# A change to a kernel

A Trainium2 kernel in raw Bass. Each change is traced through the code before it is run; then its result is given, and at the end why.

## The inputs

From the reference program:

~~~python
kernel_name = 'mk_xattn_ffn_d2_seqx_r4_6bf1f6'
~~~

The reference program's inputs, by name, type and shape:

~~~text
x: float32 [16, 128, 512]
ctx_2048: float32 [16, 128, 512]
L0_xattn_Wi: float32 [1536, 16]
L0_xattn_bi: float32 [16]
L0_xattn_Wf: float32 [1536, 16]
L0_xattn_bf: float32 [16]
L0_xattn_ln_scale: float32 [512]
L0_ffn_rms_weight: float32 [512]
L0_ffn_router_w: float32 [512, 8]
L0_ffn_w_gate: float32 [8, 512, 256]
L0_ffn_w_up: float32 [8, 512, 256]
L0_ffn_w_down: float32 [8, 256, 512]
L0_ffn_sw_gate: float32 [512, 256]
L0_ffn_sw_up: float32 [512, 256]
L0_ffn_sw_down: float32 [256, 512]
L1_xattn_q_w: float32 [512, 2048]
L1_xattn_q_b: float32 [2048]
L1_xattn_k_w: float32 [512, 2048]
L1_xattn_k_b: float32 [2048]
L1_xattn_v_w: float32 [512, 2048]
L1_xattn_v_b: float32 [2048]
L1_xattn_ki_w: float32 [512, 2048]
L1_xattn_ki_b: float32 [2048]
L1_xattn_vi_w: float32 [512, 2048]
L1_xattn_vi_b: float32 [2048]
L1_xattn_o_w: float32 [2048, 512]
L1_xattn_o_b: float32 [512]
L1_xattn_nq_s: float32 [2048]
L1_xattn_nkt_s: float32 [2048]
L1_xattn_nki_s: float32 [2048]
L1_ffn_weight: float32 [512, 512]
L1_ffn_bias: float32 [512]
~~~

## The kernel

This version passes the check below. Parts that the changes do not touch are left out, as marked.

~~~python
from contextlib import ExitStack
import numpy as np
import concourse.bass as bass
from concourse import mybir
F32 = mybir.dt.float32
F32R = mybir.dt.float32r
BF16 = mybir.dt.bfloat16
U32 = mybir.dt.uint32
ALU = mybir.AluOpType
ACT = mybir.ActivationFunctionType
AX = mybir.AxisListType.X
P = 128
B, S, D = 16, 128, 512
# ... lines 14 to 50 left out
class Phase:
# ... lines 52 to 71 left out
    def hold(self, eng, sem):
        eng.sem_inc(sem, 1)
# ... lines 74 to 77 left out
def three_passes(nc, out, lead_l, trail_l, lead_r, trail_r, first, last):
    nc.tensor.matmul(out, lead_l, lead_r, start=first, stop=False)
    nc.tensor.matmul(out, lead_l, trail_r, start=False, stop=False)
    return nc.tensor.matmul(out, trail_l, lead_r, start=False, stop=last)
class RowStats:
# ... lines 83 to 98 left out
    def root(self, act):
        act.wait_ge(self.aggregated, 1)
        self.nc.scalar.activation(self.K.rstd[:], self.K.mv[:, :, 1], ACT.Sqrt, bias=self.K.eps5[:, 0:1]
# ... lines 102 to 120 left out
def values_and_gates(nc, K, M, A, E1, x_split, lead, trail, keep, a, v_dram, tail_dram, split_dram, xn_dram, ct_dram, g_dram):
    with Phase(nc, "values") as ph:
# ... lines 123 to 146 left out
        bias = sb("bias", [64, 1])
# ... lines 148 to 162 left out
        product, even_done, odd_done = sem("product"), sem("even_done"), sem("odd_done")
# ... lines 164 to 174 left out
        ps = K.ps
# ... lines 176 to 178 left out
        def _(sp):
# ... lines 180 to 203 left out
            sp.dma_start(bias[0:H0, :], a["L0_xattn_bi"].rearrange("(h a) -> h a", a=1)).then_inc(gates_loaded, 16)
            sp.dma_start(bias[32:32 + H0, :], a["L0_xattn_bf"].rearrange("(h a) -> h a", a=1)).then_inc(gates_loaded, 16)
# ... lines 206 to 214 left out
            for u in range(UNITS):
# ... lines 216 to 233 left out
                if u in AHEAD_AT:
                    if u == AHEAD_AT[0]:
                        sp.wait_ge(x_product, (G - 1) * C + 1)
                        sp.wait_ge(split_stored, 2 * G * 16)
                        sp.wait_ge(product, OPENS[-2])
# ... lines 239 to 278 left out
        def _(pool):
            own = Own(pool, own_pool)
            nc.gpsimd.memset(w_gate[:], 0.0)
            nc.gpsimd.memset(bias[:], 0.0).then_inc(cleared, 1)
# ... lines 283 to 286 left out
            for q in range(1, QUADS):
                pool.wait_ge(raw_loaded, 16 * q)
                if q > 1:
                    pool.wait_ge(product, OPENS[q - 1])
# ... lines 291 to 302 left out
        def _(act):
            def turn_lead(t):
                g, c = divmod(t, C)
                act.wait_ge(turned, t + 1)
                nc.scalar.activation(lead[:, g, c], ps[:, bank(t), :], ACT.Copy).then_inc(lead_done, 1)
            def turn_plain(t):
                g, c = divmod(t, C)
# ... lines 310 to 315 left out
            def keep_even(u):
                room(act, u)
                act.wait_ge(product, u + 1)
# ... lines 319 to 334 left out
            for u in range(GB, UNITS):
# ... lines 336 to 347 left out
                for g in range(G):
# ... lines 349 to 360 left out
                    if at == 5:
# ... lines 362 to 375 left out
                        nc.scalar.activation(fa, fa, ACT.Ln, bias=1.0).then_inc(sp_done, 1)
# ... lines 377 to 389 left out
        def _(dve):
            own = Own(dve, own_dve)
            def turn_trail(t):
                g, c = divmod(t, C)
# ... lines 394 to 414 left out
            def open_gates(g):
# ... lines 416 to 418 left out
                nc.vector.scalar_tensor_tensor(irow[:], ps[0:32, 6, :], bias[0:32, :], part[0:32, :], ALU.add, ALU.add)
                nc.vector.scalar_tensor_tensor(part[32:64, :], ps[32:64, 6, :], bias[32:64, :], part[32:64, :], ALU.add,
# ... lines 421 to 438 left out
            def keep_odd(u):
                room(dve, u)
                dve.wait_ge(product, u + 1)
# ... lines 442 to 488 left out
        def _(pe):
            def turn(t):
                g, c = divmod(t, C)
# ... lines 492 to 500 left out
            def unit(u):
# ... lines 502 to 512 left out
                ins.then_inc(product, 1)
            def first_chunk(c):
                pe.wait_ge(trail_done, c + 1)
                pe.wait_ge(wt_done, c + 1)
                for u in range(GB):
# ... lines 518 to 520 left out
                    if c == C - 1:
                        ins.then_inc(product, 1)
# ... lines 523 to 591 left out
def heads_and_keys(nc, K, M, A, E1, tail_dram, tail_w, tail_v, ctx_dram, ln_scale, xn_dram, ct_dram, g_dram, split_dram, b_dram, k_dram, rk):
    PER = H0
# ... lines 594 to 601 left out
    with Phase(nc, "heads") as ph:
# ... lines 603 to 620 left out
        key = sb("key", [P, 2, N])
        ksq = sb("ksq", [P, 2, N])
        kbias = sb("kbias", [P, H1])
# ... lines 624 to 633 left out
        key_stored = [sem("key_stored0"), sem("key_stored1")]
        kbias_loaded = sem("kbias_loaded")
        product, key_done, ksq_done, total_done = sem("product"), sem("key_done"), sem("ksq_done"), sem("total_done")
# ... lines 637 to 639 left out
        held_act, held_pool, held_sp = sem("held_act"), sem("held_pool"), sem("held_sp")
        def after(g, n):
            if n < PER:
                return g, n
            return ((g + 1) % G if isinstance(g, int) else within(nc, (g + 1) & (G - 1), G - 1)), n - PER
        def half(g):
            return g % 2 if isinstance(g, int) else within(nc, g & 1, 1)
        def raw_heads(g):
            return hraw[:, bass.ds(half(g), 1)].rearrange("p a b h e -> p (a b h) e")
        def lagging(g, n, step):
            q, m = divmod(n, PER)
            if not isinstance(g, int) or 0 <= (g + q) * PER + m < UNITS:
                step(g + q, m)
        def keys_at(g, n, off, step, first):
            if first and n + off < PER:
                if n + off in OPENING:
                    step(g, OPENING.index(n + off))
            else:
                lagging(g, n + off - LAG, step)
        def unit_number(g, m):
            return g * PER + m
        def from_unit(g, m, least):
            return not isinstance(g, int) or unit_number(g, m) >= least
# ... lines 663 to 668 left out
        ps = K.ps
        @block.sync
        def _(sp):
# ... lines 672 to 681 left out
            sp.dma_start(kbias[:], b_dram.rearrange("(h p) -> p h", p=P), allow_slow_non_contiguous=True
                         ).then_inc(kbias_loaded, 16)
            sp.dma_start(lnb[:], ln_scale.partition_broadcast(P)).then_inc(loaded_w, 16)
            def next_raw(g, m):
                if m % 2:
                    sp.wait_ge(wt_done, unit_number(g, m) + 1)
                    ph.hold(sp, held_sp)
                    A.load_raw(sp, (m // 2 + 2) % (PER // 2))
            def body(g, first, last=False):
                for n in range(PER):
                    if n % 2 == 0:
                        k = n // 2
                        sp.wait_ge(dec_done, g * PER + n + 2)
                        ph.hold(sp, held_sp)
                        load_g(g if k < PAIRS - 4 else after(g, PER)[0], (k + 4) % PAIRS)
                    if n % 4 == 2:
                        c = n // 4
                        sp.wait_ge(qk, g * PER + n + 6)
                        ph.hold(sp, held_sp)
                        load_q(g if c == 0 else after(g, PER)[0], (c + 3) % C)
                        load_kT(after(g, PER)[0], (c + 1) % C) if c < C - 1 else None
                    if n == 0:
                        if first:
# ... lines 705 to 707 left out
                    if first and n == 1:
                        sp.wait_ge(ctx1_done, 1)
                    if first and 1 <= n <= GB:
# ... lines 711 to 715 left out
                    if n == LAG:
                        if not first:
                            sp.wait_ge(product, g * PER)
                            ph.hold(sp, held_sp)
                        sp.wait_ge(split_loaded, (g + 1) * 2 * C * 16)
                        ph.hold(sp, held_sp)
                    if n >= LAG and not last:
                        A.load_split(sp, after(g, PER)[0], n - LAG)
                    if n == LAG and last:
# ... lines 725 to 732 left out
                    keys_at(g, n, 1, next_raw, first)
# ... lines 734 to 739 left out
            for m in range(PER - LAG + 1, PER):
                if unit_number(G - 1, m) + 3 < UNITS:
# ... lines 742 to 761 left out
        def _(pool):
# ... lines 763 to 766 left out
            def mask(g, n):
                h = n % PER
                pool.wait_ge(g_ring[h // 2 % 4], (g * (PAIRS // 4) + n // 8 + 1) * 16)
                ph.hold(pool, held_pool)
# ... lines 771 to 783 left out
            def scale(g, b):
                if b == 0:
                    pool.wait_ge(fac_done, g + 1)
                    ph.hold(pool, held_pool)
# ... lines 788 to 791 left out
            def weigh(g, b):
                if b == 0:
                    pool.wait_ge(norm_done, FIRST + g + 1)
                    ph.hold(pool, held_pool)
# ... lines 796 to 799 left out
            def add(g, b):
                if b == 0:
                    pool.wait_ge(scale_done, g + 1)
                    ph.hold(pool, held_pool)
                xg = K.x[:, bass.ds(g * GB + b, 1), :].rearrange("p a d -> p (a d)")
                ins = nc.gpsimd.tensor_tensor(xg, xg, piece(sq, b).rearrange("p h e -> p (h e)"), ALU.add)
                if b == GB - 1:
                    ins.then_inc(res_done, 1)
            def body(g, first):
                for n in range(PER):
                    mask(g, n + AHEAD)
                    at = n - (9 if first else 5)
                    if g + 1 < G and 0 <= at < 3:
                        for b in ((0,), (1, 2), (3,))[at]:
                            value(g + 1, g + 1, b)
                    if not first:
                        for at, step in ((8, scale), (10, weigh), (12, add)):
                            if at <= n < at + 2:
                                step(g - 1, 2 * (n - at))
                                step(g - 1, 2 * (n - at) + 1)
            for n in range(2):
                mask(0, n)
            for b in range(GB):
                value(0, 0, b)
            for n in range(2, AHEAD):
                mask(0, n)
            pool.wait_ge(loaded_w, 16)
            body(0, True)
            for g in range(1, G):
                body(g, False)
            pool.wait_ge(E1.loaded, 48)
            pool.wait_ge(product, (G - 1) * PER)
            parts = [slice(k * 512, (k + 1) * 512) for k in range(2 * C * F // 512)]
            for k, cols in enumerate(parts):
                nc.gpsimd.tensor_scalar(E1.gate_up[0][:, cols], E1.raw[:, cols], 1.0, None, ALU.mult).then_inc(cut_lead, 1)
                if k:
                    prev = parts[k - 1]
                    pool.wait_ge(cut_lead, k)
                    nc.gpsimd.tensor_tensor(E1.gate_up[1][:, prev], E1.raw[:, prev], E1.gate_up[0][:, prev].bitcast(F32),
                                            ALU.subtract).then_inc(cut_trail, 1)
            pool.wait_ge(cut_lead, len(parts))
            nc.gpsimd.tensor_tensor(E1.gate_up[1][:, parts[-1]], E1.raw[:, parts[-1]],
                                    E1.gate_up[0][:, parts[-1]].bitcast(F32), ALU.subtract).then_inc(cut_trail, 1)
            pool.wait_ge(cut_trail, len(parts))
            Phase.clear_over(nc)
        @block.scalar
        def _(act):
            nc.scalar.activation(K.scrap[:], K.ones[:, 0:1], ACT.Exp)
            def exp(g, n, first):
                act.wait_ge(masked, g * PER + n + 1)
                if not (first and n < 2):
                    act.wait_ge(c_done, g * PER + n - 1)
                ph.hold(act, held_act)
                g1, h = after(g, n)
                for b in range(GB):
                    ins = nc.scalar.activation(dec[:, n % 2, b], gmax[:, h // 2 % 4, h % 2 * N + b * S:h % 2 * N + (b + 1) * S],
                                               ACT.Exp, scale=-1.0,
                                               bias=M.nat[:, 0, bass.ds(g1, 1), b, h:h + 1].rearrange("p a h -> p (a h)"))
                ins.then_inc(dec_done, 1)
            def quad(g, c):
                act.wait_ge(quad_turned, g * QUADS + c + 1)
                if c == 0 and g:
                    act.wait_ge(norm_done, FIRST + g - 1)
                nc.scalar.activation(hraw[:, half(g), :, 4 * c:4 * c + 4, :].rearrange("p b j e -> p b (j e)"),
                                     ps[:, 1, :].rearrange("p (b w) -> p b w", b=GB), ACT.Copy).then_inc(h_done, 1)
            def row_sums(g):
                act.wait_ge(h_done, (g + 1) * QUADS)
                nc.scalar.activation(small[:, 0], raw_heads(g)[:, :, LAST_E], ACT.Abs).then_inc(abs_done, 1)
            def square(g, part):
                if part == 0:
                    act.wait_ge(centred, g + 1)
                    act.wait_ge(res_done, FIRST + g)
                    ph.hold(act, held_act)
                rows = slice(part * 2 * H0, (part + 1) * 2 * H0)
                nc.scalar.activation(sq[:, rows], raw_heads(g)[:, rows, :], ACT.Square).then_inc(sq_done, 1)
            def deviation(g):
                act.wait_ge(var_done, g + 1)
                nc.scalar.activation(small[:, 4], small[:, 3], ACT.Sqrt, bias=K.eps6[:, 0:1]).then_inc(std_done, 1)
            def weight_lead(g, m):
                if from_unit(g, m, 2):
                    act.wait_ge(product, unit_number(g, m) - 1)
                ph.hold(act, held_act)
                A.weight_lead(act, m, g * (PER // 4) + m // 4)
            def keep_key(g, m):
                u = unit_number(g, m)
                if isinstance(g, int) and u == 0:
# ... lines 886 to 896 stand in the diff
                                     ).then_inc(ksq_done, 1)
                act.wait_ge(key_done, u + 1)
                ph.hold(act, held_act)
                act.dma_start(k_dram[m, :, bass.ds(g * N, N)], key[:, m % 2, :]).then_inc(key_stored[m % 2], 16)
            def body(g, first):
                for n in range(PER):
                    if n % 4 == 0:
                        if n:
                            quad(g, n // 4 - 1)
                        elif not first:
                            quad(g - 1, QUADS - 1)
                    keys_at(g, n, 1, weight_lead, first)
                    exp(g, n + 2, first)
                    keys_at(g, n, -1, keep_key, first)
                    if not first:
                        if n == 1:
                            row_sums(g - 1)
                        if n == 4 or n == 5:
                            square(g - 1, n - 4)
                        if n == 7:
                            deviation(g - 1)
            exp(0, 0, True)
            exp(0, 1, True)
            body(0, True)
            for g in range(1, G):
                body(g, False)
            last = G - 1
            quad(last, QUADS - 1)
            row_sums(last)
            for m in range(PER - LAG, PER + 1):
                if m + 1 < PER:
                    weight_lead(last, m + 1)
                keep_key(last, m - 1)
                if m == PER - LAG + 3:
                    square(last, 0)
                    square(last, 1)
                if m == PER - LAG + 6:
                    deviation(last)
                    act.wait_ge(early_agg, 1)
                    nc.scalar.activation(K.rstd[:, 0:EARLY], K.mv[:, 0:EARLY, 1], ACT.Sqrt, bias=K.eps5[:, 0:1]
                                         ).then_inc(early_root, 1)
                if m == PER:
                    act.wait_ge(early_ms, 1)
                    nc.scalar.activation(msq[:], msq[:], ACT.Sqrt, bias=K.eps6[:, 0:1]).then_inc(early_rms, 1)
            def keep_tail(b):
                act.wait_ge(tail_product, b + 1)
                if b == 0:
                    act.wait_ge(wt_done, UNITS)
                nc.scalar.activation(tail_v[:, :, b, :], ps[:, TAIL_BANKS[b], :].rearrange("p (h e) -> p h e", h=4), ACT.Copy
                                     ).then_inc(tail_kept, 1)
            keep_tail(0)
            act.wait_ge(sums, 1)
            nc.scalar.activation(rk[:], ps[:, 2, 0:B], ACT.Sqrt, scale=1.0 / INNER, bias=K.eps6[:, 0:1]).then_inc(rk_done, 1)
            keep_tail(1)
            act.wait_ge(late_agg, 1)
            nc.scalar.activation(K.rstd[:, EARLY:], K.mv[:, EARLY:, 1], ACT.Sqrt, bias=K.eps5[:, 0:1]).then_inc(late_root, 1)
            for b in range(2, TAIL_IN_HEADS):
                keep_tail(b)
            act.wait_ge(late_root, 1)
            act.wait_ge(tail_kept, TAIL_IN_HEADS)
            for k in range(2):
                act.wait_ge(key_stored[k], 16 * (UNITS // 2))
        @block.vector
        def _(dve):
            own = Own(dve, own_dve)
            def decayed(g, n, first):
                dve.wait_ge(qk, g * PER + n // 4 * 4 + 4)
                dve.wait_ge(dec_done, g * PER + n + 1)
                if not (first and n < RING):
                    dve.wait_ge(pv, g * QUADS + n // 4)
                nc.vector.scalar_tensor_tensor(cmat[:, n % RING].rearrange("p b s -> p (b s)"), ps[:, 2 + n % 4, :],
                                               DH0 ** -0.5, dec[:, n % 2].rearrange("p b s -> p (b s)"),
                                               ALU.mult, ALU.mult).then_inc(c_done, 1)
            def divisor(g):
                dve.wait_ge(abs_done, g + 1)
                own(nc.vector.tensor_tensor(small[:, 1], small[:, 0],
                                            M.nat[:, 1, bass.ds(g, 1)].rearrange("p a b h -> p (a b h)"), ALU.max))
                own(nc.vector.tensor_scalar(small[:, 1], small[:, 1], 1e-6, None, ALU.add))
                own(nc.vector.reciprocal(small[:, 1], small[:, 1]))
            def context_sum(g, b):
                if b == 0:
                    dve.wait_ge(loaded_ctx, (g + 1) * GB * 16)
                    if g:
                        dve.wait_ge(ctx1_done, g)
                nc.vector.tensor_reduce(piece(cmean, b), ctx[:, b, :].rearrange("p (h e) -> p h e", e=DH0), AX, ALU.add
                                        ).then_inc(csum_done, 1)
                if b == GB - 1:
                    dve.wait_ge(csum_done, (g + 1) * GB)
                    nc.vector.tensor_scalar(cmean[:], cmean[:], 1.0 / DH0, None, ALU.mult).then_inc(cmean_done, 1)
            def gather(g, c):
                dve.wait_ge(pv, g * QUADS + c + 1)
                if g or c:
                    dve.wait_ge(quad_turned, g * QUADS + c)
                nc.vector.tensor_copy(hT[:], ps[:, 0, :]).then_inc(ht_done, 1)
            def close(g, part):
                rows = slice(part * 2 * H0, (part + 1) * 2 * H0)
                ins = nc.vector.tensor_reduce(small[:, 2, rows], raw_heads(g)[:, rows, 0:LAST_E], AX, ALU.add)
                if part:
                    own(ins)
                    nc.vector.tensor_scalar(raw_heads(g)[:, :, LAST_E], small[:, 2], -1.0, None, ALU.mult).then_inc(centred, 1)
            def variance(g, part):
                dve.wait_ge(sq_done, 2 * g + part + 1)
                rows = slice(part * 2 * H0, (part + 1) * 2 * H0)
                ins = nc.vector.tensor_reduce(small[:, 3, rows], sq[:, rows], AX, ALU.add)
                if part:
                    own(ins)
                    own(nc.vector.scalar_tensor_tensor(small[:, 3], small[:, 3], 1.0 / DH0, small[:, 1], ALU.mult, ALU.mult))
                    nc.vector.tensor_tensor(small[:, 3], small[:, 3], small[:, 1], ALU.mult).then_inc(var_done, 1)
            def factor(g):
                dve.wait_ge(std_done, g + 1)
                own(nc.vector.reciprocal(small[:, 4], small[:, 4]))
# ... lines 1008 to 1014 stand in the diff
                    nc.vector.tensor_copy(t, ksq[:, 0, :]).then_inc(total_done, 1)
                else:
                    dve.wait_ge(total_done, unit_number(g, m))
                    nc.vector.tensor_tensor(t, t, ksq[:, m % 2, :], ALU.add).then_inc(total_done, 1)
            def body(g, first):
                for n in range(PER):
                    if n % 4 == 3:
                        gather(g, n // 4)
                    decayed(g, n + 1, first)
                    at = n - (7 if first else 3)
                    if g + 1 < G and at in (0, 1):
                        context_sum(g + 1, 2 * at)
                        context_sum(g + 1, 2 * at + 1)
                    keys_at(g, n, 1, weight_trail, first)
                    keys_at(g, n, -1, add_square, first)
                    if not first:
                        if n == 1:
                            divisor(g - 1)
                        if n == 1 or n == 2:
                            close(g - 1, n - 1)
                        if n == 5 or n == 6:
                            variance(g - 1, n - 5)
                        if n == 7:
                            factor(g - 1)
                        if n >= PER - GB // 2:
                            if n == PER - GB // 2:
                                dve.wait_ge(res_done, FIRST + g)
                            for b in range(2):
                                row_stats.batch((g - 1) * GB + 2 * (n - PER + GB // 2) + b)
            for b in range(GB):
                context_sum(0, b)
            decayed(0, 0, True)
            body(0, True)
            for g in range(1, G):
                body(g, False)
            last = G - 1
            def finish(m):
                if m + 1 < PER:
                    weight_trail(last, m + 1)
                add_square(last, m - 1)
            finish(PER - LAG)
            divisor(last)
            close(last, 0)
            close(last, 1)
            for m in range(1, 4):
                finish(PER - LAG + m)
            dve.wait_ge(row_stats.summed, EARLY)
            for b in range(EARLY):
                ins = nc.vector.bn_aggr(K.mv[:, b, :], K.stats[:, b, :])
            ins.then_inc(early_agg, 1)
            finish(PER - LAG + 4)
            variance(last, 0)
            finish(PER - LAG + 5)
            variance(last, 1)
            finish(PER - LAG + 6)
            factor(last)
            dve.wait_ge(early_root, 1)
            early = slice(0, EARLY)
            own(nc.vector.reciprocal(K.rstd[:, early], K.rstd[:, early]))
            own(nc.vector.tensor_tensor(msq[:], K.mv[:, early, 1], K.rstd[:, early], ALU.mult))
            nc.vector.tensor_tensor(msq[:], msq[:], K.rstd[:, early], ALU.mult).then_inc(early_ms, 1)
            dve.wait_ge(fac_done, G)
            for b in range(GB):
                r = slice(b * H0, (b + 1) * H0)
                ins = nc.vector.tensor_tensor(sq[:, r, :], raw_heads(last)[:, r, :],
                                              small[:, 5, r].unsqueeze(2).broadcast_to([P, H0, DH0]), ALU.mult)
            own(ins)
            finish(PER - 1)
            finish(PER)
            out = sq[:].rearrange("p (b h) e -> p b (h e)", b=GB)
            own(nc.vector.tensor_tensor(out, out, lnb[:].unsqueeze(1).broadcast_to([P, GB, D]), ALU.mult))
            xg = K.x[:, last * GB:, :]
            own(nc.vector.tensor_tensor(xg, xg, out, ALU.add))
            for b in range(last * GB, B):
                row_stats.batch(b)
            dve.wait_ge(early_rms, 1)
            own(nc.vector.reciprocal(msq[:], msq[:]))
            own(nc.vector.tensor_tensor(E1.scale[:, early], K.rstd[:, early], msq[:], ALU.mult))
            dve.wait_ge(row_stats.summed, B)
            for b in range(last * GB, B):
                ins = nc.vector.bn_aggr(K.mv[:, b, :], K.stats[:, b, :])
            ins.then_inc(late_agg, 1)
            dve.wait_ge(rk_done, 1)
            own(nc.vector.reciprocal(rk[:], rk[:]))
        @block.tensor
        def _(pe):
            def scores(g, n, first):
                c = n // 4
                pe.wait_ge(kT_ring[c % C], (g + c // C + 1) * 16)
                pe.wait_ge(q_ring[c % 2], (g * (C // 2) + c // 2 + 1) * 16)
                if not (first and n < 4):
                    pe.wait_ge(c_done, g * PER + n)
                for b in range(GB):
                    for j in range(4):
                        r, s = slice(32 * j, 32 * j + 32), slice(b * S, (b + 1) * S)
                        ins = nc.tensor.matmul(ps[:, 2 + j, s], kT[r, c % C, s], q[r, c % 2, s], start=True, stop=True)
                        if b == GB - 1:
                            ins.then_inc(qk, 1)
            def outputs(g, c):
                if c == 0:
                    pe.wait_ge(ctx1_done, g + 1)
                if g or c:
                    pe.wait_ge(ht_done, g * QUADS + c)
                pe.wait_ge(c_done, g * PER + 4 * c + 4)
                for b in range(GB):
                    for j in range(4):
                        ins = nc.tensor.matmul(ps[32 * j:32 * j + 32, 0, b * S:(b + 1) * S], ctx1[:, half(g), b, 4 * c + j, :],
                                               cmat[:, j, b, :], start=True, stop=True)
                ins.then_inc(pv, 1)
            def turn_heads(g, c):
                pe.wait_ge(ht_done, g * QUADS + c + 1)
                if g or c:
                    pe.wait_ge(h_done, g * QUADS + c)
                for b in range(GB):
                    ins = nc.tensor.transpose(ps[:, 1, b * P:(b + 1) * P], hT[:, b * S:(b + 1) * S], K.ident[:])
                ins.then_inc(quad_turned, 1)
            def keys(g, m):
                u = unit_number(g, m)
                if m == 0:
                    pe.wait_ge(split_loaded, (g + 1) * 2 * C * 16)
# ... lines 1135 to 1140 stand in the diff
                                       part(1, c), c == 0, c == C - 1)
                ins.then_inc(product, 1)
            def body(g, first):
                for n in range(PER):
                    keys_at(g, n, 0, keys, first)
                    if n % 4 == 2:
                        scores(g, n + 2, first)
                        outputs(g, n // 4)
                    if n % 4 == 3:
                        turn_heads(g, n // 4)
            scores(0, 0, True)
            body(0, True)
            for g in range(1, G):
                body(g, False)
            for m in range(PER - LAG, PER):
                keys(G - 1, m)
            pe.wait_ge(tail_loaded, 32)
            pe.wait_ge(h_done, G * QUADS)
            tail_unit(nc, ps, split, tail_w, 0).then_inc(tail_product, 1)
            pe.wait_ge(total_done, UNITS)
            for b in range(B):
                ins = nc.tensor.matmul(ps[:, 2, b:b + 1], total[:, b * S:(b + 1) * S], K.ones[:, 0:1],
                                       start=True, stop=True)
            ins.then_inc(sums, 1)
            for b in range(1, TAIL_IN_HEADS):
                tail_unit(nc, ps, split, tail_w, b).then_inc(tail_product, 1)
def mlstm(nc, K, E1, x_split, a, tail_dram, tail_w, tail_v, v_dram, split_dram, ct_dram, k_dram, rk):
    xn_dram = nc.dram_tensor("xn_turned", [C, P, T], F32).ap()
    g_dram = nc.dram_tensor("running_max", [H0 * T], F32).ap()
    with Phase(nc, "mlstm") as ph:
        M, A = Gates(), Ahead()
        M.nat = ph.sb("nat", [P, 2, G, GB, H0])
        A.ctx, A.kT = ph.sb("ctx", [P, GB, D]), ph.sb("kT", [P, C, N])
        A.q, A.gmax = ph.sb("q", [P, 2, N]), ph.sb("gmax", [P, 4, 2 * N])
        A.out = E1.raw[:, 0:4 * GB * DH1].rearrange("p (k b d) -> p k b d", k=4, b=GB)
        A.v_stored = ph.sem("v_stored")
        A.loaded_ctx = ph.sem("loaded_ctx")
        A.g_ring = [ph.sem(f"g_ring{k}") for k in range(4)]
        A.q_ring = [ph.sem(f"q_ring{k}") for k in range(2)]
        A.kT_ring = [ph.sem(f"kT_ring{c}") for c in range(C)]
        A.raw = nc.alloc_sbuf_tensor_at("key_raw", [P, 2, C, 2 * P], F32, offset=KEY_RAW)
        A.wl = nc.alloc_sbuf_tensor_at("key_lead", [P, 2, C, P], F32R, offset=KEY_SPLIT)
        A.wt = nc.alloc_sbuf_tensor_at("key_trail", [P, 2, C, P], F32R, offset=KEY_SPLIT + 2 * C * P * 4)
        A.raw_loaded = [ph.sem("raw_loaded0"), ph.sem("raw_loaded1")]
        A.split_loaded, A.wl_done, A.wt_done = ph.sem("split_loaded"), ph.sem("wl_done"), ph.sem("wt_done")
        def load_raw(sp, pair):
            sp.dma_start(A.raw[:, pair % 2], a["L1_xattn_ki_w"][:, pair * 2 * P:(pair + 1) * 2 * P].rearrange(
                "(c p) n -> p c n", p=P)).then_inc(A.raw_loaded[pair % 2], 16)
        def load_split(sp, g, part):
            k, c = divmod(part, C)
            half = g % 2 if isinstance(g, int) else within(nc, g & 1, 1)
            sp.dma_start(E1.split[:, bass.ds(half, 1), k, c].rearrange("p a n -> p (a n)").bitcast(F32),
                         split_dram[k, c, :, bass.ds(g * N, N)]).then_inc(A.split_loaded, 16)
        def weight_lead(act, m, loads):
            act.wait_ge(A.raw_loaded[m // 2 % 2], (loads + 1) * 16)
            nc.scalar.activation(A.wl[:, m % 2], A.raw[:, m // 2 % 2, :, (m % 2) * P:(m % 2 + 1) * P], ACT.Copy
                                 ).then_inc(A.wl_done, 1)
        def weight_trail(dve, u):
            m = u % H1
            dve.wait_ge(A.wl_done, u + 1)
            nc.vector.tensor_tensor(A.wt[:, m % 2], A.raw[:, m // 2 % 2, :, (m % 2) * P:(m % 2 + 1) * P],
                                    A.wl[:, m % 2].bitcast(F32), ALU.subtract).then_inc(A.wt_done, 1)
        A.load_raw, A.load_split, A.weight_lead, A.weight_trail = load_raw, load_split, weight_lead, weight_trail
        with Phase(nc, "of_ctx") as sub:
            lead, keep, trail = sub.sb("lead", [P, G, C, N], F32R), sub.sb("keep", [32, GB, S]), sub.sb("trail", [P, G, C, N], F32R)
            values_and_gates(nc, K, M, A, E1, x_split, lead, trail, keep, a, v_dram, tail_dram, split_dram, xn_dram, ct_dram, g_dram)
        heads_and_keys(nc, K, M, A, E1, tail_dram, tail_w, tail_v, a["ctx_2048"], a["L0_xattn_ln_scale"], xn_dram, ct_dram, g_dram, split_dram,
                       a["L1_xattn_ki_b"], k_dram, rk)
def choose(nc, K, R, ph, block, bank, logits, meanwhile):
    sb, sem = ph.sb, ph.sem
    top = sb("top", [P, B, 8])
    idx = sb("idx", [P, B, 8], U32)
    pos = sb("pos", [P, B, 2])
    row = sb("row", [P, B])
    chosen = sb("chosen", [P, 2, B, E])
    both = sb("both", [P, B, E])
    number = sb("number", [P, B, E])
    tile_number = sb("tile_number", [P, TILES + 1, E])
    tile_size = sb("tile_size", [P, E, B])
    before = sb("before", [P, P])
# ... lines 1221 to 1327 left out
def turned_and_shared(nc, K, R, E1, tail_w, tail_v, v_dram, lead, trail, normal, logits, rows_dram, gate_up_dram, rk, rk_dram):
# ... lines 1329 to 1331 left out
    with Phase(nc, "shared") as ph:
# ... lines 1333 to 1354 left out
        ps = K.ps
# ... lines 1356 to 1389 left out
        def _(act):
            act.wait_ge(ms_done, 1)
            nc.scalar.activation(square[:], square[:], ACT.Sqrt, bias=K.eps6[:, 0:1]).then_inc(rms_done, 1)
            act.wait_ge(E1.small_loaded, 32)
            nc.scalar.activation(rw[:, :, 0, :], E1.rw[:], ACT.Copy).then_inc(rw_lead, 1)
            def turned_rows(g, at):
                for c in chunks(g)[at]:
                    bank = ps[:, 4 * (g % 2) + c, :]
                    act.wait_ge(turned, through(g, c))
                    nc.scalar.activation(lead[:, c, g * N:(g + 1) * N], bank, ACT.Identity, scale=E1.wcol[:, c:c + 1]
# ... lines 1400 to 1403 left out
            def keep_logits(g):
                act.wait_ge(tail_stored, 16)
                act.wait_ge(upright, g + 1)
                nc.scalar.activation(logits[:, g * GB:(g + 1) * GB, :],
                                     logit_bank(g)[:, 0:GB * E].rearrange("p (b e) -> p b e", b=GB),
                                     ACT.Identity).then_inc(logit_done, 1)
            first, rest = slice(0, 1), slice(1, C)
# ... lines 1411 to 1416 left out
            for g in range(2, G):
                keep_across(g - 2)
                turned_rows(g, first)
# ... lines 1420 to 1598 left out
def routed_experts(nc, K, R, E1, rows_dram, hid_dram, y_dram, weights, parked, parked_raw, ct_dram, v_w):
# ... lines 1600 to 1605 left out
    with Phase(nc, "routed") as ph:
# ... lines 1607 to 1639 left out
        held_act, held_sp = sem("held_act"), sem("held_sp")
# ... lines 1641 to 1644 left out
        ps = K.ps
# ... lines 1646 to 1652 left out
        def counts(t, least):
            return not isinstance(t[0], int) or number(t) >= least
# ... lines 1655 to 1672 left out
        def from_tile(t, least):
            return not isinstance(t[0], int) or tile_of(t) >= least
# ... lines 1675 to 1682 left out
        def _(sp):
            def load_rows(t):
                n = number(t)
                if counts(t, 2):
                    sp.wait_ge(turned, n - 1)
                    ph.hold(sp, held_sp)
# ... lines 1689 to 1695 left out
            def load_ring(t):
                n, m = tile_of(t), t[1] % DEEP
                if from_tile(t, DEEP):
                    sp.wait_ge(ht_done, n - DEEP + 1)
                    ph.hold(sp, held_sp)
# ... lines 1701 to 1703 left out
                ph.hold(sp, held_sp)
                sp.dma_start(ring[m], hid_dram[bass.ds(n, 1)].rearrange("n p f -> p (n f)")
                             ).then_inc(ring_loaded[m], 16)
            def store_y(t):
                n, m = tile_of(t), t[1]
                sp.wait_ge(y_done, n + 1)
                ph.hold(sp, held_sp)
# ... lines 1711 to 1721 left out
        def _(pool):
# ... lines 1723 to 1756 left out
            last = slice((G - 1) * N, G * N)
            parts = [[ct_dram[c, :, last] for c in range(C)]]
            parts += [[v_w[c * P:(c + 1) * P, q * N:(q + 1) * N] for c in range(C)] for q, _ in DEFERRED]
            for piece in range(PIECES):
                k, c = divmod(piece, C)
# ... lines 1762 to 1765 left out
        def _(act):
# ... lines 1767 to 1775 left out
            def lead_of(t):
# ... lines 1777 to 1780 left out
                ph.hold(act, held_act)
# ... lines 1782 to 1785 left out
            def silu(t):
# ... lines 1787 to 1790 left out
                ph.hold(act, held_act)
                nc.scalar.activation(gated[:, par, :], ps[:, 2 + par, 0:F], ACT.Silu).then_inc(silu_done, 1)
            def keep_hidden(t):
# ... lines 1794 to 1797 left out
                ph.hold(act, held_act)
                nc.scalar.activation(hidT[:, par], ps[:, 4 + par, 0:F], ACT.Copy).then_inc(hidT_done, 1)
            def store_hidden(t):
                n, par = number(t), t[1] % 2
                act.wait_ge(hidT_done, n + 1)
                ph.hold(act, held_act)
# ... lines 1804 to 1827 left out
            def hidden_lead(t):
# ... lines 1829 to 1832 left out
                ph.hold(act, held_act)
                nc.scalar.activation(hl[:, m % 2].rearrange("p f s -> p (f s)"), ring[m], ACT.Copy
                                     ).then_inc(hl_done, 1)
            def keep(t):
# ... lines 1837 to 1840 left out
                ph.hold(act, held_act)
                nc.scalar.activation(y[:, m, :], ps[:, (6 + m % 4) % 8, :], ACT.Copy).then_inc(y_done, 1)
            def second_slot(t):
# ... lines 1844 to 1846 left out
                if isinstance(t[0], int) and t == (0, 5):
# ... lines 1848 to 1859 left out
        def _(dve):
# ... lines 1861 to 1917 left out
            def parked_piece(piece, part):
                k, c = divmod(piece, C)
# ... lines 1920 to 2011 left out
def queries(nc, K, R, A, L, parked, wo, q_ahead, prob, y_dram, w_dram, b_dram, q_dram, v_dram, rstd, tern_w, tern_dram):
# ... lines 2013 to 2017 left out
    with Phase(nc, "queries") as ph:
# ... lines 2019 to 2032 left out
        bias = sb("bias", [P, H1])
# ... lines 2034 to 2042 left out
        wl_done, wt_done, product, head_done, sq_done, total_done = (
            sem("wl_done"), sem("wt_done"), sem("product"), sem("head_done"), sem("sq_done"), sem("total_done"))
# ... lines 2045 to 2060 left out
        ps = K.ps
# ... lines 2062 to 2084 left out
        def _(sp):
# ... lines 2086 to 2090 left out
            sp.dma_start(bias[:], b_dram.rearrange("(h p) -> p h", p=P), allow_slow_non_contiguous=True).then_inc(bias_loaded, 16)
# ... lines 2092 to 2107 left out
            for u, (h, g) in enumerate(UNITS):
# ... lines 2109 to 2124 left out
                if u == 50:
# ... lines 2126 to 2129 left out
                    sp.wait_ge(product, LAST[5] + 1)
# ... lines 2131 to 2141 left out
        def _(pool):
# ... lines 2143 to 2150 left out
            for p in range(EARLY, PAIRS):
                pool.wait_ge(raw_loaded[p % 2], 16 * (p // 2 + 1))
                pool.wait_ge(product, LAST[p - EARLY] + 1)
# ... lines 2154 to 2158 left out
            for b in range(B):
                pool.wait_ge(product, BIASED + b)
# ... lines 2161 to 2164 left out
        def _(act):
# ... lines 2166 to 2171 left out
            def root(g):
                act.wait_ge(aggregated, g + 1)
                nc.scalar.activation(K.rstd[:, g * GB:(g + 1) * GB], K.mv[:, g * GB:(g + 1) * GB, 1], ACT.Sqrt,
                                     bias=K.eps5[:, 0:1]).then_inc(rooted, 1)
            def turn_lead(t):
                g, c = divmod(t, C)
# ... lines 2178 to 2200 left out
            for u, (h, g) in enumerate(UNITS):
                act.wait_ge(product, u + 1)
                if u >= HEADS_RING:
                    act.wait_ge(q_stored[u % HEADS_RING], 16 * (u // HEADS_RING))
                nc.scalar.activation(head[:, u % HEADS_RING, :], ps[:, u % 4, :], ACT.Identity, bias=bias[:, h:h + 1]
# ... lines 2206 to 2208 left out
                nc.scalar.activation(sq[:, u % 2, :], ps[:, u % 4, :], ACT.Square, bias=bias[:, h:h + 1]
# ... lines 2210 to 2224 left out
                if u == ROOTED:
                    act.wait_ge(sums, 1)
                    nc.scalar.activation(rstd[:, 0:GB], ps[:, 6, 0:GB], ACT.Sqrt, scale=1.0 / INNER, bias=K.eps6[:, 0:1]
                                         ).then_inc(std_done, 1)
                    nc.scalar.activation(K.scrap[:], K.ones[:, 0:1], ACT.Exp)
                if u in EXPS:
                    j = EXPS[u]
                    act.wait_ge(max_done, j + 1)
                    act.wait_ge(product, LAST[5] + 1)
                    for b in range(GB):
                        ins = nc.scalar.activation(prob[:, j, b, :], ps[:, 4 + j, b * S:(b + 1) * S], ACT.Exp,
                                                   bias=row[:, j, 1, b:b + 1], scale=rstd[:, b:b + 1],
# ... lines 2237 to 2240 left out
        def _(dve):
# ... lines 2242 to 2276 left out
            def turn_trail(t):
                g, c = divmod(t, C)
# ... lines 2279 to 2281 left out
            def add_square(u):
                h, g = UNITS[u]
                t = total[:, g * N:(g + 1) * N]
                dve.wait_ge(sq_done, u + 1)
                if h == 0:
                    nc.vector.tensor_copy(t, sq[:, u % 2, :]).then_inc(total_done, 1)
                else:
                    dve.wait_ge(total_done, max(v for v in range(u) if UNITS[v][1] == g) + 1)
                    nc.vector.tensor_tensor(t, t, sq[:, u % 2, :], ALU.add).then_inc(total_done, 1)
# ... lines 2291 to 2299 left out
            for u in range(len(UNITS)):
                g, k = divmod(u, FIRST_HEADS)
# ... lines 2302 to 2304 left out
                add_square(u)
# ... lines 2306 to 2364 left out
        def _(pe):
            def turn(t):
                g, c = divmod(t, C)
# ... lines 2368 to 2395 left out
            for u, (h, g) in enumerate(UNITS):
# ... lines 2397 to 2408 left out
                ins.then_inc(product, 1)
# ... lines 2410 to 2452 left out
def attend_and_last(nc, K, A, L, wo, q_ahead, prob, q_dram, k_dram, v_dram, rq, rk_dram, tern_dram, out):
# ... lines 2454 to 2456 left out
    with Phase(nc, "attend") as ph:
# ... lines 2458 to 2486 left out
        own_dve, row_done, held_sp, held_act = sem("own_dve"), sem("row_done"), sem("held_sp"), sem("held_act")
        def group(it):
            return it >> 2 if isinstance(it, int) else within(nc, it >> 2, G - 1)
        def quad_of(it):
            return it & 3 if isinstance(it, int) else within(nc, it & 3, QUADS - 1)
        def half(g):
            return g % 2 if isinstance(g, int) else within(nc, g & 1, 1)
# ... lines 2494 to 2501 left out
        def ahead(it, par, j, d, step):
            q, k = divmod(j + d, 4)
            if not isinstance(it, int) or 0 <= it + q < IT:
# ... lines 2505 to 2509 left out
        tern_loaded, staged, rows_turned, lead_done, trail_done, product, y_done, stored = (
            sem("tern_loaded"), sem("staged"), sem("rows_turned"), sem("lead_done"), sem("trail_done"),
            sem("product"), sem("y_done"), sem("stored"))
        early, late = slice(0, EARLY), slice(EARLY, B)
        block = ph.block()
        ps = K.ps
        @block.sync
        def _(sp):
# ... lines 2518 to 2533 left out
            def loads(it):
                for j in range(4):
                    sp.wait_ge(kn_done, (it - 1) * 4 + j + 1)
                    ph.hold(sp, held_sp)
                    load_k(it, j)
                    i, m = (it, j - 1) if j else (it - 1, 3)
                    if not (isinstance(i, int) and i == 0):
                        sp.wait_ge(scores, (i - 1) * 4 + m + 1)
                        ph.hold(sp, held_sp)
                        load_q(i, m)
                    i, m = (it, 0) if j == 3 else (it - 1, j + 1)
                    if not (isinstance(i, int) and i == 0):
                        sp.wait_ge(mixed, (i - 1) * 4 + m + 1)
                        ph.hold(sp, held_sp)
# ... lines 2548 to 2593 left out
        def _(act):
# ... lines 2595 to 2597 left out
            def softmax(it, j):
                n, g = it * 4 + j, group(it)
                act.wait_ge(max_done, n + 1)
                ph.hold(act, held_act)
                for b in range(GB):
                    ins = nc.scalar.activation(prob[:, j % 2, b, :], ps[:, j % 2, b * S:(b + 1) * S], ACT.Exp,
                                               bias=row[:, j % 2, 1, b:b + 1], scale=rq[:, bass.ds(g * GB + b, 1)],
# ... lines 2605 to 2609 left out
            def head(it, par, j):
                act.wait_ge(mixed, it * 4 + j + 1)
                ph.hold(act, held_act)
                nc.scalar.activation(ol[:, par, j, :], ps[:, 4 + j % 2, :], ACT.Identity,
                                     bias=vbias[:, bass.ds(quad_of(it) * 4 + j, 1)]).then_inc(ol_done, 1)
            def weight_lead(i):
                nc.scalar.activation(wol[:, i], raw[:, i], ACT.Copy).then_inc(wol_done, 1)
            def body(it, par):
                for j in range(4):
                    if not (isinstance(it, int) and it * 4 + j == 0):
# ... lines 2620 to 2622 left out
                    if isinstance(it, int) and it == 1:
# ... lines 2624 to 2630 left out
            nc.scalar.activation(K.rstd[:, early], K.mv[:, early, 1], ACT.Sqrt, bias=K.eps5[:, 0:1]).then_inc(early_root, 1)
# ... lines 2632 to 2634 left out
            for b in range(EARLY):
                nc.scalar.activation(L.normal[:, b, :], K.x[:, b, :], ACT.Identity, scale=K.rstd[:, b:b + 1],
                                     bias=L.shift[:, b:b + 1]).then_inc(normal_done, 1)
# ... lines 2638 to 2643 left out
            nc.scalar.activation(K.rstd[:, late], K.mv[:, late, 1], ACT.Sqrt, bias=K.eps5[:, 0:1]).then_inc(late_root, 1)
# ... lines 2645 to 2647 left out
        def _(dve):
            for first in (acc_done, ot_done,):
                dve.sem_inc(first, FIRST)
# ... lines 2651 to 2655 left out
            def keys(it, j):
                if not (isinstance(it, int) and it == 0):
                    dve.wait_ge(k_ring[j], it * 16)
                if j == 0 and not (isinstance(it, int) and it < QUADS):
# ... lines 2660 to 2688 left out
            def body(it, par):
                for j in range(4):
# ... lines 2691 to 2695 left out
                    if isinstance(it, int) and it == 1 and j == 3:
# ... lines 2697 to 2699 left out
                    if isinstance(it, int) and it >= IT - 2:
# ... lines 2701 to 2728 left out
            def finish(g):
                for b in range(g * GB, (g + 1) * GB):
                    dve.wait_ge(product, b + 1)
# ... lines 2732 to 2757 left out
        def _(pe):
            pe.sem_inc(final, FIRST)
            pe.sem_inc(scores, OPENED)
            def n_before(it, j):
                return not isinstance(it, int) or it * 4 + j >= 2
            def score(it, j):
                if not (isinstance(it, int) and it == 0):
# ... lines 2765 to 2779 left out
            def mix(it, j):
                pe.wait_ge(probT_done, FIRST + it * 4 + j + 1)
                if not (isinstance(it, int) and it == 0):
# ... lines 2783 to 2789 left out
            def output(it, par, b):
                if isinstance(it, int) and it == 0 and b == 0:
# ... lines 2792 to 2795 left out
                if not isinstance(it, int) or it * GB + b >= 2:
# ... lines 2797 to 2828 left out
            def products(g):
                pe.wait_ge(trail_done, (g + 1) * C)
                for b in range(g * GB, (g + 1) * GB):
# ... lines 2832 to 2840 left out
                    ins.then_inc(product, 1)
# ... lines 2842 to 2859 left out
def two_layers(nc, a, out):
# ... lines 2861 to 2880 left out
    with ExitStack() as stack:
# ... lines 2882 to 2888 left out
        K.ps = stack.enter_context(nc.psum_tensor("banks", [P, 8, 512], F32))
# ... lines 2890 to 2906 left out
        L = LastWeights()
# ... lines 2908 to 2936 left out
~~~

## The check

Each version is built for the chip and then run in the instruction-level simulator with its race detector on. The run must end, and the outputs must be finite and agree with the reference within bounds. A version can fail by a data race, a semaphore race, a deadlock, NaN or inf, wrong values, a read of memory that it has not written, or a refusal by the build. The simulator fills memory that was never written with NaN and refuses most reads of bytes that still belong to an earlier tile.

## Change 1, to the kernel above

~~~diff
--- before.py
+++ after.py
@@ -886,11 +886,6 @@
                     act.wait_ge(kbias_loaded, 16)
                 act.wait_ge(product, u + 1)
                 if from_unit(g, m, 2):
-                    act.wait_ge(key_stored[m % 2], (g * (PER // 2) + m // 2) * 16)
-                ph.hold(act, held_act)
-                nc.scalar.activation(key[:, m % 2, :], ps[:, 6 + m % 2, :], ACT.Identity, bias=kbias[:, m:m + 1]
-                                     ).then_inc(key_done, 1)
-                if from_unit(g, m, 2):
                     act.wait_ge(total_done, u - 1)
                 ph.hold(act, held_act)
                 nc.scalar.activation(ksq[:, m % 2, :], ps[:, 6 + m % 2, :], ACT.Square, bias=kbias[:, m:m + 1]
@@ -1008,7 +1003,17 @@
                 nc.vector.tensor_tensor(small[:, 5], small[:, 4], small[:, 1], ALU.mult).then_inc(fac_done, 1)
             def weight_trail(g, m):
                 A.weight_trail(dve, unit_number(g, m))
+            def bias_key(g, m):
+                u = unit_number(g, m)
+                if u == 0:
+                    dve.wait_ge(kbias_loaded, 16)
+                dve.wait_ge(product, u + 1)
+                if u >= 2:
+                    dve.wait_ge(key_stored[m % 2], (g * (PER // 2) + m // 2) * 16)
+                nc.vector.tensor_scalar(key[:, m % 2, :], ps[:, 6 + m % 2, :], kbias[:, m:m + 1], None, ALU.add
+                                        ).then_inc(key_done, 1)
             def add_square(g, m):
+                bias_key(g, m)
                 dve.wait_ge(ksq_done, unit_number(g, m) + 1)
                 t = total[:, bass.ds(g * N, N)]
                 if m == 0:
@@ -1135,6 +1140,7 @@
                 pe.wait_ge(wt_done, u + 1)
                 if from_unit(g, m, 2):
                     pe.wait_ge(ksq_done, u - 1)
+                    pe.wait_ge(key_done, u - 1)
                 part = lambda k, c: split[:, bass.ds(half(g), 1), k, c, :].rearrange("p a n -> p (a n)")
                 for c in range(C):
                     ins = three_passes(nc, ps[:, 6 + m % 2, :], wl[:, m % 2, c, :], wt[:, m % 2, c, :], part(0, c),
~~~

### Trace

1. The diff, hunk by hunk.
 - ACT `keep_key`: drops the `key_stored` wait, one `ph.hold`, and the Identity activation from bank `6 + m % 2` to `key[:, m % 2]` with its `key_done` increment. The Square to `ksq` and the store of `key` remain.
 - DVE: adds `bias_key`, with waits on `kbias_loaded`, `product` and `key_stored`, a `tensor_scalar` from bank `6 + m % 2` to `key`, and the `key_done` increment. `add_square` calls it first.
 - PE `keys`: adds `pe.wait_ge(key_done, u - 1)` for u >= 2.

2. Operands of the new instruction. `nc.vector.tensor_scalar(key[:, m % 2, :], ps[:, 6 + m % 2, :], kbias[:, m:m + 1], None, ALU.add)` has one PSUM tensor, a `[P, 1]` fp32 scalar and an SBUF output. `kbias` is `[P, H1]`, and both tensors are 128 partitions of fp32. The Trainium skill's PSUM page allows VectorE one tensor input from PSUM, and a pointer scalar does not count. Identity with bias and an add of that bias give the same value. The operands are legal and the arithmetic matches.

3. Is `kbias` present at its first read on DVE? At u = 0 `dve.wait_ge(kbias_loaded, 16)` precedes the instruction, and the sync queue's load increments by 16. ACT keeps its own wait at u = 0 for the Square. Later units follow in each queue. This closes on those two waits.

4. Does the `key` ring still hold?
 - Units 0 and 1 write slots 0 and 1 with no store wait.
 - Unit 2 waits `key_stored[0] >= 16`, which is unit 0's store.
 - A middle unit with g = 1, m = 0 waits `key_stored[0] >= (PER // 2) * 16`, which is every even store of group 0.
 - The last unit, g = G - 1 and m = PER - 1, waits for all odd stores but its own.
 The store of u is issued after `act.wait_ge(key_done, u + 1)`, and that write itself waited for the store of u - 2. Each slot semaphore therefore has one store in flight, and no partial increments of two DMAs mix. `key_done` has only DVE as its incrementer now. The ring holds, with no semaphore race.

5. Can PE overwrite a bank too early? Unit u writes bank `6 + m % 2`, last used by u - 2. PE waits `ksq_done >= u - 1` and `key_done >= u - 1`, so both readers of u - 2 are finished. For u = 2 both values are 1. At the tail, `pe.wait_ge(total_done, UNITS)` comes after the last add, which DVE issues after the last `bias_key`; the page states that VectorE's queue is strict FIFO. `TAIL_BANKS` is in left-out lines, so tail unit 0's bank cannot be named.

6. Does a cycle arise, now that ACT waits for DVE inside `keep_key`?
 - In one body trip ACT runs `weight_lead`, `exp(g, n + 2)`, then `keep_key`. DVE runs `gather`, `decayed(g, n + 1)`, `weight_trail`, then `add_square`. `decayed(g, n + 1)` needs `exp(g, n + 1)`, from ACT's previous trip. `weight_trail` needs `wl_done`, which ACT gives before `keep_key`.
 - `bias_key(u)` needs the store of u - 2, issued in an earlier ACT call, and `product >= u + 1`, issued by PE one step earlier.
 - PE's unit u needs `key_done` only for u - 2, which is the step before on DVE.
 - `add_square` then waits `ksq_done >= u + 1`. ACT's Square for u needs `total_done >= u - 1`, meaning unit u - 2, and does not need `key_done` of u.
 No link of the loop points forward.

7. The steps of the other head work. `divisor` waits `abs_done` at n = 1, after DVE's own `add_square`; ACT's `row_sums` follows its `keep_key`, which that `add_square` releases. At n = 7 ACT's `deviation` and DVE's `factor` have the same order. In the epilogue `finish(PER - LAG + 6)` precedes `factor(last)`, and ACT's `deviation(last)` comes after the matching `keep_key`. `early_rms` follows `keep_key(last, PER - 1)`, released by `finish(PER)`, and DVE waits on `early_rms` only afterwards. No deadlock is seen.

8. What orders the two readers of one product bank? On ACT the lines are `act.wait_ge(product, u + 1)`, `act.wait_ge(total_done, u - 1)`, then the Square of `ps[:, 6 + m % 2, :]`. On DVE they are `dve.wait_ge(product, u + 1)`, the `key_stored` wait, then `tensor_scalar` of the same `ps[:, 6 + m % 2, :]`.
 - Unit 0: both engines wait for `kbias_loaded` 16 and `product` 1, then read bank 6 on all four quadrants.
 - Unit 2: ACT waits `product` 3 and `total_done` 1; DVE waits `product` 3 and `key_stored[0]` 16. Both read bank 6 again.
 - Last unit: `product` UNITS releases both, on bank 7.
 `ksq_done` is waited on only after `tensor_scalar` has been issued, and `key_done` only after the Square has been issued. Neither read waits for the other. Formerly the Identity and Square readers were both on ACT, one after the other.

9. Do two reads matter? No bytes change, so a plain memory hazard does not exist. The Trainium skill's PSUM page, however, counts ScalarE-read with VectorE-read on one bank and quadrant as a `PSUM_COLLISION`, with no arbitration, and says colliding readers mostly get wrong data. Quadrants coincide here, since each read covers all 128 partitions. The suspicion stands: the accesses are an unordered bank conflict in every unit whose reads overlap.

10. Weighing. Ring slots, semaphore counts, bank reuse by PE and progress all close on printed waits. The remaining fault is the unordered pair of full-bank reads by ACT and DVE, possible from the first unit onward. A detector that includes PSUM bank conflicts should report it; if it treated two reads as harmless, the values would agree. The forecast is a data race in the form of a bank conflict on banks 6 and 7.

Verdict before the run: it fails with a data race (chance of passing: 32 in 100).

### Result

The version failed with a data race.

~~~text
PsumBankConflict: PSUM bank conflict (core 0): DVE READ(banks) and the earlier Activation READ(banks) both use PSUM bank 6, partitions 0-31, and nothing orders them: the earlier instruction is Activation instruction #161 and engine DVE is only synchronized with Activation instructions through #156.
Prior Instruction I-2752 : ACT Activation out=[dt.float32@heads_ksq_set:[[1024, 128], [1, 512]]] in=[dt.float32@banks_set+3072:[[4096, 128], [1, 512]], dt.float32@heads_kbias_set:[[16, 128], [1, 1]], 1, 0] func=ActivationFunctionType.Square  update:S[heads_ksq_done]++1
Current Instruction I-3990 : DVE TensorScalarPtr wait:S[heads_product]>=1 out=[dt.float32@heads_key_set:[[1024, 128], [1, 512]]] in=[dt.float32@banks_set+3072:[[4096, 128], [1, 512]], dt.float32@heads_kbias_set:[[16, 128], [1, 1]]] op0=AluOpType.add reverse0=False op1=AluOpType.bypass reverse1=False apply_transpose=False is_tensor_scalar_addr=False is_scalar_tensor_tensor=False is_tensor_tensor_scan=False negate_second_output=False  update:S[heads_key_done]++1
~~~

## Trying a fix

Step 8 named this pair: I-2752 is ACT's Square and I-3990 is DVE's `tensor_scalar`, both on bank 6. DVE is synchronized only through Activation #156, short of #161. Waiting for `ksq_done` before `bias_key` orders them; making Square wait for `key_done` would need a new ACT wait.

~~~diff
--- before.py
+++ after.py
@@ -1014,6 +1014,6 @@
                                         ).then_inc(key_done, 1)
             def add_square(g, m):
+                dve.wait_ge(ksq_done, unit_number(g, m) + 1)
                 bias_key(g, m)
-                dve.wait_ge(ksq_done, unit_number(g, m) + 1)
                 t = total[:, bass.ds(g * N, N)]
                 if m == 0:
~~~

For every unit `ksq_done >= u + 1` now puts DVE's read after the Square. The next Square on that bank follows through `total_done` and `product`. ACT issues the Square before it waits for `key_done`, so no cycle forms; counts and space totals stay the same. The remaining risk is a second conflict hidden by the first, for instance in the left-out tail banks, which seems small. Chance of passing: 88 in 100.

The patched version passed the check.

The pass confirms that one order between the two reads suffices, and shows no second fault; the patched version was not run on a chip. It cures the fault and keeps the bias add on DVE, giving up only the overlap of both reads in a unit. The try's "would need a new ACT wait" is false: `keep_key` already holds `act.wait_ge(key_done, u + 1)`, which could move above the Square.

## Why change 1 failed

The deciding rule comes from the message and from the Trainium skill's PSUM page: two engines must not access one bank and quadrant at once, two reads included. Before the change Identity and Square were both on ACT, so the bank had one reading engine.

A run on the chip would go wrong when the reads overlap: the page reports `PSUM_COLLISION`, status 1004 and mostly wrong data for colliding reads. That this kernel's timing makes them overlap there is likely, not run.

The trace in hindsight. The forecast was right, by the right cause. Steps 8 and 9 decided it, one with the missing order and the other with the rule for two reads. Step 5 left `TAIL_BANKS` open because it stands in left-out lines; the patched version met no conflict there. Step 10's doubt whether the detector treats two reads as harmless is settled: it reports READ against READ. The first run stopped at this conflict; the pass of the patched version, with one wait moved, agrees with the ring and progress findings of steps 4 to 7.

To carry over. When an access to PSUM moves to another engine, check that waits order it, directly or through a chain, against every access of a different engine to the same bank and quadrant, reads against reads included. A shared wait on the producer leaves two readers free to collide.
